# A change to a kernel

A Trainium2 kernel in raw Bass. Each change is traced through the code before it is run; then its result is given, and at the end why.

## The inputs

From the reference program:

~~~python
kernel_name = 'mk_seq_postln_d2_jaxref_r8_a54be9'
~~~

The reference program's inputs, by name, type and shape:

~~~text
L0_attn_x: float32 [2, 512, 512]
L0_attn_wq: float32 [512, 4096]
L0_attn_wk: float32 [512, 1024]
L0_attn_wv: float32 [512, 1024]
L0_attn_wo: float32 [4096, 512]
L0_ffn_W_gate: float32 [1376, 512]
L0_ffn_W_up: float32 [1376, 512]
L0_ffn_W_down: float32 [512, 1376]
L1_attn_Wq: float32 [512, 512]
L1_attn_Wk: float32 [512, 128]
L1_attn_Wv: float32 [512, 128]
L1_attn_Wo: float32 [512, 512]
L1_ffn_weight: float32 [512, 512]
L1_ffn_lora_A: float32 [8, 512, 16]
L1_ffn_lora_B: float32 [8, 16, 512]
L1_ffn_gw1: float32 [32, 512]
L1_ffn_gb1: float32 [32]
L1_ffn_ln_gamma: float32 [32]
L1_ffn_ln_beta: float32 [32]
L1_ffn_gw2: float32 [8, 32]
L1_ffn_gb2: float32 [8]
~~~

## The kernel

This version passes the check below. Parts that the changes do not touch are left out, as marked.

~~~python
from contextlib import ExitStack
import math
import numpy as np
import concourse.bass as bass
from concourse import mybir
from concourse.alu_op_type import AluOpType as ALU
F32 = mybir.dt.float32
F32R = mybir.dt.float32r
BF16 = mybir.dt.bfloat16
ACT = mybir.ActivationFunctionType
P = 128
BATCH, SEQ, D = 2, 512, 512
TOK = BATCH * SEQ
TILES = TOK // P
SEQ_TILES = SEQ // P
# ... lines 16 to 62 left out
        mm = pe.matmul(out, a, b, start=(n == 0), stop=(n == len(steps) - 1))
    mm.then_inc(done, 1)
def attention0(nc, t, x_T, weight_stream, x_rows, cos_T, sin_T, masks, ident_in, psum):
    ctx = ExitStack()
    with ctx:
        def sb(name, shape, dt=F32):
            return ctx.enter_context(nc.sbuf_tensor(name, shape, dt))
        sem = lambda name: ctx.enter_context(nc.semaphore(name))
# ... lines 71 to 98 left out
        gate = sb("gate", [P, 2])
        rows, ident = t["rows"], t["ident"]
# ... lines 101 to 118 left out
        y_ready, y_added = sem("y_ready"), sem("y_added")
# ... lines 120 to 192 left out
        def _(act):
# ... lines 194 to 236 left out
            def split_weight(i, n, kind, g, h):
# ... lines 238 to 244 left out
                count, stage = loads(i, n)
# ... lines 246 to 324 left out
        def _(pool):
# ... lines 326 to 351 left out
            def normalise(i, s):
                width = key_tiles(s % 4)[1] * P
# ... lines 354 to 363 left out
        def _(dve):
# ... lines 365 to 391 left out
            def mask_rows(i, s):
                width = key_tiles(s % 4)[1] * P
# ... lines 394 to 407 left out
            def normalise(i, s):
                invert(i, s)
                dve.wait_ge(inv_done, SLOTS * i + s + 1)
                width = key_tiles(s % 4)[1] * P
# ... lines 412 to 461 left out
            def add_output(i, s, last):
                row = rows[:, (s // 4) % 2 * SEQ_TILES + s % 4, :]
# ... lines 464 to 508 left out
        def _(pe):
            def project(i, a, steps=(0, 3 * KC), arriving=False):
# ... lines 511 to 519 left out
                for n in range(*steps):
# ... lines 521 to 523 left out
                    mm = pe.matmul(ps_a[a % 2][:, :], w[hi][:, k, :], part[:, k, cols], start=(n == 0),
# ... lines 525 to 536 left out
            def scores(i, s):
                u, qt = divmod(s, 4)
                first, count = key_tiles(qt)
                keys = slice(first * P, (first + count) * P)
                at = slice(qt * P, (qt + 1) * P)
                for pair in range(2):
                    if s >= 1:
                        pe.wait_ge(masked, GROUP0 * (SLOTS * i + s - 1) + 2 * pair + 2)
                    for h in (2 * pair, 2 * pair + 1):
# ... lines 546 to 548 left out
                        for n, (q, k) in enumerate(steps):
                            mm = pe.matmul(ps_s[pair][:, (h % 2) * 2 * P:((h % 2) * 2 + count) * P], q[:, u % 2, h, at],
                                           k[:, u % 2, keys], start=(n == 0), stop=(n == 2))
                    mm.then_inc(scored, 1)
            def turn_probs(i, s, last):
                pe.wait_ge(probs_done, GROUP0 * (SLOTS * i + s + 1))
                for kb in range(key_tiles(s % 4)[1]):
# ... lines 556 to 558 left out
                    for h in range(GROUP0):
                        mm = pe.transpose(ps_t[kb][:, h * P:(h + 1) * P], probs[:, s % 2, h, kb * P:(kb + 1) * P],
                                          ident[:, :])
                    mm.then_inc(pT_ready, 1)
            def apply_probs(i, s):
                u, qt = divmod(s, 4)
                g, b = divmod(u, 2)
                first, count = key_tiles(qt)
# ... lines 567 to 630 left out
def layout0(inputs):
# ... lines 632 to 637 left out
    def add(pair, n):
# ... lines 639 to 661 left out
F_TILES = -(-F0 // P)
class Norm:
    def __init__(self, ctx, nc, name, rows, ident, eps, eps_set, transposed=True):
        sb = lambda n, shape: ctx.enter_context(nc.sbuf_tensor(f"{name}_{n}", shape, F32))
        sem = lambda n: ctx.enter_context(nc.semaphore(f"{name}_{n}"))
        self.rows, self.ident = rows, ident
# ... lines 668 to 671 left out
        self.eps, self.eps_set = eps, eps_set
# ... lines 673 to 684 left out
    def root(self, act, t):
        act.wait_ge(self.var_done, t + 1)
        act.activation(self.deviation[:, t:t + 1], self.mean_var[:, t, 1:2], ACT.Sqrt,
                       bias=self.eps[:, 0:1]).then_inc(self.sqrt_done, 1)
    def scale(self, dve, t):
# ... lines 690 to 694 left out
    def turn(self, pe, t):
# ... lines 696 to 698 left out
        for k in range(KC):
            mm = pe.transpose(self.banks[t % 2][:, k * P:(k + 1) * P], self.rows[:, t, k * P:(k + 1) * P], self.ident[:, :])
# ... lines 701 to 726 left out
    def on_scalar(self, act, transposed=True):
        act.wait_ge(self.eps_set, 1)
        act.wait_ge(self.var_done, TILES)
        act.activation(self.deviation[:, :], self.mean_var[:, :, 1], ACT.Sqrt,
                       bias=self.eps[:, 0:1]).then_inc(self.sqrt_done, 1)
# ... lines 732 to 735 left out
    def on_tensor(self, pe, tiles=range(TILES)):
        for t in tiles:
# ... lines 738 to 740 left out
            for k in range(KC):
                mm = pe.transpose(self.banks[t % 2][:, k * P:(k + 1) * P], self.rows[:, t, k * P:(k + 1) * P],
                                  self.ident[:, :])
            mm.then_inc(self.turned, 1)
class Ahead:
    def __init__(self, nc, at, weights_at, banks, sems):
# ... lines 747 to 751 left out
        width = D + 2 * D // 4
# ... lines 753 to 761 left out
        self.weight_in, self.w_hi_done, self.w_lo_done, self.constants_in, self.y_ready, self.y_added = sems
# ... lines 763 to 768 left out
def feed_forward0(nc, t, weight_stream, w_qkv, cos_in, sin_in, mask_in, psum):
    ctx = ExitStack()
    with ctx:
        def sb(name, shape, dt=F32):
            return ctx.enter_context(nc.sbuf_tensor(name, shape, dt))
        sem = lambda name: ctx.enter_context(nc.semaphore(name))
        rows = t["rows"]
        next_at = aligned(nc.sbuf_base)
        hT = sb("f0_hT", [P, F_TILES, 2, TOK], F32R)
# ... lines 778 to 786 left out
        norm = t["norms"][0].attach(psum[6:8], xT_hi, xT_lo)
# ... lines 788 to 795 left out
        y_ready, y_added = ahead.y_ready, ahead.y_added
# ... lines 797 to 821 left out
        def _(act):
# ... lines 823 to 826 left out
            def gates(f):
# ... lines 828 to 892 left out
        def _(pe):
# ... lines 894 to 906 left out
            for tile in range(TILES):
                if tile >= 2:
                    pe.wait_ge(y_added, tile - 1)
# ... lines 910 to 914 left out
def layout_ffn0(inputs):
    pad = F_TILES * P - F0
    blocks = []
    up, gate = (np.pad(inputs[n], ((0, pad), (0, 0))).T.reshape(KC, P, F_TILES, P).transpose(2, 1, 0, 3)
# ... lines 919 to 940 left out
TURNED_WIDTH = (SEQ, SEQ, 2 * P)
# ... lines 942 to 952 left out
PARTS_AFTER = {0: [], 1: [], 2: [0], 3: [1], 4: [2], 5: [3, 4], 6: [5], 7: [6]}
EXPERTS, RANK, GATE_H = 8, 16, 32
LORA = EXPERTS * RANK
# ... lines 956 to 962 stand in the diff
    with ctx:
        def sb(name, shape, dt=F32):
            return ctx.enter_context(nc.sbuf_tensor("a1_" + name, shape, dt))
        sem = lambda name: ctx.enter_context(nc.semaphore("a1_" + name))
        rows, ident = t["rows"], t["ident"]
        def over(name, shape, at, dt=F32):
            return nc.alloc_sbuf_tensor_at("f1_" + name, shape, dt, offset=at)
# ... lines 970 to 975 left out
        kT_at = aligned(nc.sbuf_base)
# ... lines 977 to 1008 left out
        side_raw = over("side_raw", [P, KC, SIDE], staged_at)
        b_raw = over("b_raw", [P, D], staged_at + 4 * KC * SIDE)
        main_raw = [over(f"main_raw{n}", [P, 2, D], xT_at + 4 * (2 * pT_size + n * 2 * D)) for n in range(2)]
# ... lines 1012 to 1035 stand in the diff
        shift = over_by("shift", [P, TILES])
        names, at = {}, 0
        for name, width in SMALL.items():
            names[name] = small[:, at:at + width]
            at += width
        norm = t["norms"][1]
        norm2 = t["norms"][2].attach(psum[4:6], xT_hi, xT_lo)
        last = t["norms"][3]
# ... lines 1044 to 1050 stand in the diff
        tok_done = sem("tok_done")
        part_ready, part_hi, part_lo = sem("part_ready"), sem("part_hi"), sem("part_lo")
        v_hi_done, v_lo_done = sem("v_hi_done"), sem("v_lo_done")
        stack_in = [sem(f"stack_in{n}") for n in range(2)]
# ... lines 1055 to 1059 left out
        inv_done, low_read, summed, finished = sem("inv_done"), sem("low_read"), sem("summed"), sem("finished")
        out_turned, out_hi, out_lo = sem("out_turned"), sem("out_hi"), sem("out_lo")
        y_ready, y_added = sem("y_ready"), sem("y_added")
        side_in, main_in = sem("side_in"), sem("main_in")
        side_hi_done, side_lo_done = sem("side_hi_done"), sem("side_lo_done")
        main_hi_done, main_lo_done = sem("main_hi_done"), sem("main_lo_done")
        side_ready, low_copied, h_copied = sem("side_ready"), sem("low_copied"), sem("h_copied")
        step_done, var_ready, dev_done, gap_ready, share_done = (sem("step_done"), sem("var_ready"), sem("dev_done"),
# ... lines 1068 to 1073 stand in the diff
        block = ctx.enter_context(nc.Block())
        def weight_block(k):
            return wo_hi[:, k % KC, :], wo_lo[:, k % KC, :], staged[:, k % 2, 0:D]
        def part_tiles(j):
            kind, n = TURNS[j]
            bank = ps_part[j % 2]
            if kind == "q":
                cols = slice(n * P, (n + 1) * P)
                return (qT_hi[:, :, cols], qT_lo[:, :, cols], bank[:, :].rearrange("p (k c) -> p k c", k=KC))
            cols = slice(n * SEQ, (n + 1) * SEQ)
# ... lines 1084 to 1086 left out
        def maxima_before(qt):
            return ROW_TILES.index(qt) + 1
# ... lines 1089 to 1091 left out
        def _(sp):
# ... lines 1093 to 1110 left out
            sp.wait_ge(pads_set, 1)
# ... lines 1112 to 1116 left out
            for u in range(2, UNITS1):
# ... lines 1118 to 1125 left out
                if u == KV1 + 1:
                    sp.dma_start(small[:, :], small_in).then_inc(main_in, 16)
# ... lines 1128 to 1134 left out
        def _(act):
# ... lines 1136 to 1155 left out
            def exps(s):
                h = s % GROUP1
                for qt in ROW_TILES:
                    act.wait_ge(max_done, SEQ_TILES * s + maxima_before(qt))
                    act.activation(row_probs(s, qt), row_probs(s, qt), ACT.Exp, bias=neg_max[:, h, qt:qt + 1],
                                   scale=-1.0).then_inc(exp_done, 1)
            def high_turned(s):
# ... lines 1163 to 1166 left out
                for piece in (1, 2):
                    width = TURNED_WIDTH[piece]
                    act.wait_ge(pT_ready, PIECES * s + piece + 1)
                    act.activation(pT_hi[:, s % 2, piece, 0:width], ps_t[piece][:, 0:width], ACT.Copy).then_inc(pT_hi_done, 1)
# ... lines 1171 to 1184 left out
            act.wait_ge(pads_set, 3)
# ... lines 1186 to 1199 left out
                    high_values(u + 1)
            def high_out(tile):
                act.wait_ge(out_turned, tile + 1)
                act.activation(outT_hi[:, :, tile * P:(tile + 1) * P], out_bank(tile), ACT.Copy).then_inc(out_hi, 1)
# ... lines 1204 to 1209 stand in the diff
                               scale=last.inv_deviation[:, tile:tile + 1]).then_inc(last.normed, 1)
            for tile in range(4):
                high_out(tile)
            act.wait_ge(main_in, 48)
# ... lines 1214 to 1218 left out
            for tile in range(TILES):
                if tile >= 2:
                    if tile == 2:
                        act.wait_ge(main_lo_done, KC)
                    norm2.high(act, tile - 2)
                if tile >= 3:
                    low_rows(tile - 3)
# ... lines 1226 to 1240 stand in the diff
                act.activation(low_T_hi[:, part * 512:(part + 1) * 512], ps_low[part][:, :], ACT.Copy).then_inc(low_hi_done, 1)
            for tile in range(TILES):
                last.root(act, tile)
                if tile >= 1:
# ... lines 1245 to 1247 left out
        def _(pool):
            def weights(ks):
                for k in ks:
                    hi, lo, raw = weight_block(k)
                    pool.wait_ge(w_hi_done, k + 1)
                    pool.tensor_tensor(lo, raw, hi.bitcast(F32), ALU.subtract).then_inc(w_lo_done, 1)
            pool.memset(k_stack[:, :, :, :].bitcast(F32), 0.0).then_inc(pads_set, 1)
            pool.memset(v_now[:, :, :, :].bitcast(F32), 0.0).then_inc(pads_set, 1)
            pool.wait_ge(pads_set, 2)
            pool.memset(v_now[:, :, :, HALF + ONE_AT:HALF + ONE_AT + 1].bitcast(F32), 1.0).then_inc(pads_set, 1)
            for tile in range(TILES):
                pool.wait_ge(sin_done, 4 * (tile + 1))
                pool.tensor_tensor(q_tok[:, tile, :], by_cos[:, 0:D], by_sin[:, 0:D], ALU.add).then_inc(tok_done, 1)
                pool.tensor_tensor(k_tok[:, tile, :], by_cos[:, D:], by_sin[:, D:], ALU.add).then_inc(tok_done, 1)
            def low_values(u):
                pool.wait_ge(v_hi_done, u + 1)
                at = v_now[:, u % 2, :, HALF:HALF + 2 * HD1]
                pool.tensor_tensor(at[:, :, HD1:2 * HD1], v_tok[:, u, :, :], at[:, :, 0:HD1].bitcast(F32),
                                   ALU.subtract).then_inc(v_lo_done, 1)
            def low_turned(s):
# ... lines 1268 to 1272 left out
                pool.tensor_tensor(pT_lo[:, s % 2, 0, :], pT_raw[:, s % 2, :], pT_hi[:, s % 2, 0, :].bitcast(F32),
                                   ALU.subtract).then_inc(pT_lo_pool, 1)
            def finish(n):
# ... lines 1276 to 1279 left out
                pool.tensor_tensor(o_tok[:, b * SEQ_TILES:(b + 1) * SEQ_TILES, at:at + PAIR_ROWS].rearrange(
                    "p t (h d) -> p t h d", d=HD1), o_sum[:, :, :, :],
                                   inv_sum[:, :, :].rearrange("p t (h a) -> p t h a", a=1).broadcast_to(
                                       [P, SEQ_TILES, 2, HD1]), ALU.mult).then_inc(finished, 1)
            def side_weight(k):
# ... lines 1285 to 1287 left out
                pool.tensor_tensor(side_lo[:, k, :], side_raw[:, k, :], side_hi[:, k, :].bitcast(F32),
                                   ALU.subtract).then_inc(side_lo_done, 1)
# ... lines 1290 to 1292 left out
            for s in range(SLOTS1 + 2):
# ... lines 1294 to 1296 left out
                if s % 2 == 1 and s >= 3:
                    finish((s - 3) // 2)
                if h == 2 and 2 <= u + 1 < UNITS1:
                    low_values(u + 1)
                if SIDE_SLOT <= s < SIDE_SLOT + KC:
                    side_weight(s - SIDE_SLOT)
            pool.memset(ones[:, :], 1.0).then_inc(ones_set, 1)
            for k in range(KC):
                pool.wait_ge(main_hi_done, k + 1)
                pool.tensor_tensor(main_lo[:, k, :], main_raw[k // 2][:, k % 2, :], main_hi[:, k, :].bitcast(F32),
                                   ALU.subtract).then_inc(main_lo_done, 1)
            pool.wait_ge(main_hi_done, KC + 1)
            pool.tensor_tensor(b_lo[:, :], b_raw[:, :], b_hi[:, :].bitcast(F32), ALU.subtract).then_inc(main_lo_done, 1)
        @block.vector
        def _(dve):
            ahead.add_row(dve, rows, norm, TILES - 1)
            norm.scale(dve, TILES - 1)
            dve.wait_ge(constants_in, 48)
            def rotate(tile):
# ... lines 1316 to 1321 left out
                for source, n, at in ((q_in, HEADS1, 0), (k_in, KV1, D)):
                    out = by_cos[:, at:at + n * HD1].rearrange("p (h d) -> p h d", d=HD1)
                    dve.tensor_tensor(out, source, c.rearrange("p (a d) -> p a d", a=1).broadcast_to([P, n, HD1]),
                                      ALU.mult).then_inc(cos_done, 1)
                    out = by_sin[:, at:at + n * HD1].rearrange("p (h d) -> p h d", d=HD1)
                    for to, of in ((slice(0, half), slice(half, HD1)), (slice(half, HD1), slice(0, half))):
                        dve.tensor_tensor(out[:, :, to], source[:, :, of],
                                          s_[:, to].rearrange("p (a d) -> p a d", a=1).broadcast_to([P, n, half]),
                                          ALU.mult).then_inc(sin_done, 1)
            def low_part(j):
                dve.wait_ge(part_hi, j + 1)
                hi, lo, turned = part_tiles(j)
                dve.tensor_tensor(lo, turned, hi.bitcast(F32), ALU.subtract).then_inc(part_lo, 1)
# ... lines 1335 to 1344 left out
            def low_turned(s):
                for piece in (1, 2):
                    width = TURNED_WIDTH[piece]
                    dve.wait_ge(pT_hi_done, 2 * s + piece)
                    dve.tensor_tensor(pT_lo[:, s % 2, piece, 0:width], ps_t[piece][:, 0:width],
                                      pT_hi[:, s % 2, piece, 0:width].bitcast(F32), ALU.subtract).then_inc(pT_lo_dve, 1)
            def join(n):
# ... lines 1352 to 1355 left out
                dve.reciprocal(inv_sum[:, :, :], turned[:, :, :, ONE_AT]).then_inc(inv_done, 1)
# ... lines 1357 to 1359 left out
                dve.tensor_tensor(o_sum[:, :, :, :], turned[:, :, :, 0:HD1], o_sum[:, :, :, :], ALU.add).then_inc(summed, 1)
            for tile in range(TILES):
                rotate(tile)
                if tile < 2:
                    norm.split_low(dve, TILES - 2 + tile)
# ... lines 1365 to 1377 left out
                    join((s - 3) // 2)
            steps = [0]
            def step(instruction):
# ... lines 1381 to 1390 stand in the diff
                dve.tensor_tensor(outT_lo[:, :, at], out_bank(tile), outT_hi[:, :, at].bitcast(F32),
                                  ALU.subtract).then_inc(out_lo, 1)
            def add_output(tile):
                dve.wait_ge(y_ready, tile + 1)
                dve.tensor_tensor(rows[:, tile, :], ps_y[tile % 2][:, :], rows[:, tile, :], ALU.add).then_inc(y_added, 1)
# ... lines 1396 to 1404 stand in the diff
                dve.reciprocal(last.inv_deviation[:, one], last.deviation[:, one]).then_inc(last.inv_done, 1)
# ... lines 1406 to 1415 stand in the diff
                    norm2.split_low(dve, tile - 2)
                if tile >= 3:
                    gate_rows(tile - 3)
# ... lines 1419 to 1488 stand in the diff
                dve.tensor_tensor(low_T_lo[:, cols], ps_low[part][:, :], low_T_hi[:, cols].bitcast(F32),
                                  ALU.subtract).then_inc(low_lo_done, 1)
            for tile in range(TILES):
                dve.wait_ge(sum_ready, tile + 1)
                dve.tensor_tensor(rows[:, tile, :], ps_main[tile % AHEAD][:, :], rows[:, tile, :], ALU.add).then_inc(sum_added, 1)
# ... lines 1494 to 1500 left out
        def _(pe):
            def turn_part(j):
# ... lines 1503 to 1511 left out
                for k, piece in enumerate(pieces):
                    mm = pe.transpose(ps_part[j % 2][:, k * P:(k + 1) * P], piece, ident[:, :])
                mm.then_inc(part_ready, 1)
            def scores(s):
# ... lines 1516 to 1518 left out
                for piece, tiles in enumerate(((3,), (2, 0), (1,))):
                    if s >= 1:
                        pe.wait_ge(max_done, SEQ_TILES * (s - 1) + maxima_before(tiles[-1]))
                    for n, qt in enumerate(tiles):
                        at = SCORES_AT[qt][1]
                        mm = pe.matmul(ps_s[piece][:, at:at + (qt + 1) * P],
# ... lines 1525 to 1527 left out
                    mm.then_inc(scored, 1)
            def turn(s):
                pe.wait_ge(exp_done, SEQ_TILES * (s + 1))
                for piece, tiles in enumerate(((0,), (1, 3), (2,))):
# ... lines 1532 to 1536 left out
                    for kb in tiles:
                        for qt in range(kb, SEQ_TILES):
                            at = TURNED_AT[kb][1] + (qt - kb) * P
                            mm = pe.transpose(ps_t[piece][:, at:at + P], row_probs(s, qt)[:, kb * P:(kb + 1) * P], ident[:, :])
                    mm.then_inc(pT_ready, 1)
            def apply(s):
# ... lines 1543 to 1550 left out
                for kb in KEY_TILES:
                    piece, at = TURNED_AT[kb]
                    width = SEQ - kb * P
                    for part in (pT_hi, pT_lo):
                        mm = pe.matmul(ps_o[:, kb * P:SEQ], v_now[:, u % 2, kb, window:window + P],
# ... lines 1556 to 1560 left out
            def turn_output(n):
# ... lines 1562 to 1564 left out
                for j in range(SEQ_TILES):
                    mm = pe.transpose(ps_turn[:, j * P:(j + 1) * P], oT_now[:, j * P:(j + 1) * P], ident[:, :])
                mm.then_inc(o_turned, 1)
            pe.wait_ge(w_lo_done, KC)
            for tile in range(TILES):
# ... lines 1570 to 1579 left out
                if tile == 2:
                    pe.wait_ge(ahead.y_added, TILES)
# ... lines 1582 to 1584 left out
            pe.wait_ge(norm.lo_done, TILES)
# ... lines 1586 to 1601 left out
            def turn_out(tile):
# ... lines 1603 to 1605 left out
                for k in range(KC):
                    mm = pe.transpose(ps_out[tile % 2][:, k * P:(k + 1) * P], o_tok[:, tile, k * P:(k + 1) * P],
                                      ident[:, :])
                mm.then_inc(out_turned, 1)
            def project_out(tile):
                pe.wait_ge(out_lo, tile + 1)
                if tile >= 2:
                    pe.wait_ge(y_added, tile - 1)
                at = slice(tile * P, (tile + 1) * P)
                three(pe, ps_y[tile % 2][:, :], [(outT_hi[:, k, at], outT_lo[:, k, at], wo_hi[:, k, :], wo_lo[:, k, :])
                                                 for k in range(KC)], y_ready)
            def side(tile):
                pe.wait_ge(norm2.lo_done, tile + 1)
                if tile >= 2:
                    pe.wait_ge(low_copied, tile - 1)
                at = slice(tile * P, (tile + 1) * P)
                three(pe, ps_side[tile % 2][:, 0:SIDE], [(xT_hi[:, k, at], xT_lo[:, k, at], side_hi[:, k, :], side_lo[:, k, :])
                                                         for k in range(KC)], side_ready)
            def main(tile):
                at = slice(tile * P, (tile + 1) * P)
                for k in range(KC):
# ... lines 1627 to 1632 stand in the diff
                    mm = pe.matmul(ps_main[tile % AHEAD][:, :], a[:, at], b[:, :], start=False, stop=(a is low_T_lo))
                mm.then_inc(sum_ready, 1)
            pe.wait_ge(max_done, SEQ_TILES * SLOTS1)
            turn_out(0)
# ... lines 1637 to 1643 left out
            for tile in range(TILES):
# ... lines 1645 to 1647 left out
                if tile == 3:
                    pe.wait_ge(side_lo_done, KC)
                if tile >= 3:
                    side(tile - 3)
# ... lines 1652 to 1682 stand in the diff
                main(tile)
                low_rank(tile)
def layout1(inputs):
    qkv = np.concatenate([inputs["L1_attn_Wq"], inputs["L1_attn_Wk"], inputs["L1_attn_Wv"]], 1)
    return {"weights_qkv1": qkv.reshape(KC, P, D + 2 * KV1 * HD1), "weights_o1": inputs["L1_attn_Wo"].reshape(KC, P, D)}
def tables1():
    inv = (1.0 / 500000.0 ** (np.arange(0, HD1, 2, dtype=np.float32) / HD1)).astype(np.float32)
    ang = np.arange(SEQ, dtype=np.float32)[:, None] * inv[None, :]
    tile = lambda a: np.ascontiguousarray(a.astype(np.float32).reshape(SEQ_TILES, P, HD1).transpose(1, 0, 2))
    q, k = np.arange(P)[:, None], np.arange(P)[None, :]
    mask = np.concatenate([np.zeros((P, SEQ - P)), np.where(k <= q, 0, MASKED)], 1).astype(np.float32)
    return {"cos1": tile(np.concatenate([np.cos(ang), np.cos(ang)], 1)),
            "sin1": tile(np.concatenate([-np.sin(ang), np.sin(ang)], 1)), "mask1": mask}
def layout_ffn1(inputs):
# ... lines 1697 to 1707 stand in the diff
        ident = ctx.enter_context(nc.sbuf_tensor("identity", [P, P], F32))
        psum = [ctx.enter_context(nc.psum_tensor(f"bank{n}", [P, 512], F32)) for n in range(8)]
        x_stage = rows[:, :, :].rearrange("p t d -> p (t d)").rearrange("p (k c) -> p k c", k=KC)
        eps = ctx.enter_context(nc.sbuf_tensor("eps", [P, 1], F32))
        eps_set = ctx.enter_context(nc.semaphore("eps_set"))
        norms = [Norm(ctx, nc, f"n{n}", rows, ident, eps, eps_set, transposed=n < 3) for n in range(4)]
        t = {"rows": rows, "ident": ident, "x_stage": x_stage, "norms": norms, "eps": eps, "eps_set": eps_set}
        attention0(nc, t, a["x_T"], a["weights0"], a["x_rows"], a["cos0"], a["sin0"], a["mask0"], a["ident"], psum)
        sem = lambda name: ctx.enter_context(nc.semaphore(name))
        t["ahead_sems"] = ([sem(f"a1_weight_in{k}") for k in range(KC)], sem("a1_w_hi_done"), sem("a1_w_lo_done"),
                           sem("a1_constants_in"), sem("f0_y_ready"), sem("f0_y_added"))
        feed_forward0(nc, t, a["weights_f0"], a["weights_qkv1"], a["cos1"], a["sin1"], a["mask1"], psum)
        attention1(nc, t, a["weights_o1"],
                   a["weights_f1"], a["lora_b"], a["small_f1"], out, psum)
def kernel(**inputs):
    from concourse import bacc
    from concourse.bass_utils import run_bass_kernel_spmd
    inputs = {k: np.asarray(v) for k, v in inputs.items()}
    arrays = {**layout0(inputs), **tables0(), **layout_ffn0(inputs), **layout1(inputs), **tables1(), **layout_ffn1(inputs)}
    arrays = {k: np.ascontiguousarray(v) for k, v in arrays.items()}
# ... lines 1728 to 1733 left out
~~~

## The check

Each version is built for the chip and then run in the instruction-level simulator with its race detector on. The run must end, and the outputs must be finite and agree with the reference within bounds. A version can fail by a data race, a semaphore race, a deadlock, NaN or inf, wrong values, a read of memory that it has not written, or a refusal by the build. The simulator fills memory that was never written with NaN and refuses most reads of bytes that still belong to an earlier tile.

## Change 1, to the kernel above

~~~diff
--- before.py
+++ after.py
@@ -956,7 +956,7 @@
 CAPACITY = int(3.0 * TOK / EXPERTS)
 ALPHA = 1.0 / RANK
 SIDE = 256
-SMALL = {"gb1": GATE_H, "gamma": GATE_H, "beta": GATE_H, "gw2": EXPERTS * GATE_H, "gb2": EXPERTS, "index": EXPERTS}
+SMALL = {"gb1": GATE_H, "gamma": GATE_H, "beta": GATE_H, "gw2": 4 * EXPERTS, "gb2": EXPERTS, "index": EXPERTS}
 AHEAD = 6
 def attention1(nc, t, w_o, w_f1, lora_b_in, small_in, result, psum):
     ctx = ExitStack()
@@ -1012,24 +1012,25 @@
         main_hi, main_lo = (over(f"main_{n}", [P, KC, D], stack_at + 4 * KC * D * i, F32R) for i, n in enumerate(("hi", "lo")))
         b_hi, b_lo = (over(f"b_{n}", [P, D], pT_raw_at + 4 * D * i, F32R) for i, n in enumerate(("hi", "lo")))
         low_T_hi, low_T_lo = (over(f"low_T_{n}", [P, TOK], k_tok_at + 4 * TOK * i, F32R) for i, n in enumerate(("hi", "lo")))
-        products = over("products", [P, TILES, EXPERTS, GATE_H], kT_at)
         small = sb("small", [P, sum(SMALL.values())])
         low = sb("low", [P, TILES, LORA])
         h = sb("h", [P, TILES, GATE_H])
-        squares = sb("squares", [P, TILES, GATE_H])
+        hT = sb("hT", [P, 2, P])
         taken = [by_at]
         def over_by(name, shape, dt=F32):
             at = taken[0]
             taken[0] = aligned(at + 4 * math.prod(shape[1:]))
             return over(name, shape, at, dt)
-        mean, var, dev, gap, total = (over_by(n, [P, TILES]) for n in ("mean", "var", "dev", "gap", "total"))
+        dev, gap, total = (over_by(n, [P, TILES]) for n in ("dev", "gap", "total"))
+        h_stats = over_by("h_stats", [P, TILES, 6])
+        h_moments = over_by("h_moments", [P, TILES, 2])
         gates = over_by("gates", [P, TILES, EXPERTS])
         top = over_by("top", [P, TILES, 8])
         top_index = over_by("top_index", [P, TILES, 8], mybir.dt.uint32)
         top_at = over_by("top_at", [P, TILES, 8])
         share = over_by("share", [P, 2, TILES])
         chosen = over_by("chosen", [P, 2, TILES, EXPERTS])
-        count = over_by("count", [P, 2, EXPERTS])
+        count = over_by("count", [P, 2, 2, EXPERTS])
         allowed = over_by("allowed", [P, 2, EXPERTS])
         weight = over_by("weight", [P, 2, TILES, EXPERTS])
         ones = over_by("ones", [P, P])
@@ -1044,7 +1045,10 @@
         ps_q, ps_kv, ps_part = psum[2:4], psum[6:8], psum[4:6]
         ps_s, ps_t, ps_o, ps_turn = psum[0:3], psum[3:6], psum[6], psum[7]
         ps_out, ps_y, ps_side = psum[0:2], psum[2:4], psum[6:8]
-        ps_main, ps_count, ps_low = psum[0:6], psum[6], psum[6:8]
+        ps_main, ps_low = psum[0:6], psum[6:8]
+        ps_hT = [psum[1][:, 0:P], psum[6][:, 0:P]]
+        ps_gates = [psum[1][:, P:P + 4 * EXPERTS], psum[6][:, P:P + 4 * EXPERTS]]
+        ps_count = psum[6][:, 2 * P:2 * P + 2 * EXPERTS]
         constants_in, weight_in, w_hi_done, w_lo_done = ahead.constants_in, ahead.weight_in, ahead.w_hi_done, ahead.w_lo_done
         pads_set = sem("pads_set")
         qkv_ready, cos_done, sin_done, v_done = sem("qkv_ready"), sem("cos_done"), sem("sin_done"), sem("v_done")
@@ -1068,6 +1072,7 @@
                                                                  sem("gap_ready"), sem("share_done"))
         ones_set, count_ready, counted, weighted = sem("ones_set"), sem("count_ready"), sem("counted"), sem("weighted")
         low_turned_done, low_hi_done, low_lo_done = sem("low_turned"), sem("low_hi_done"), sem("low_lo_done")
+        h_done, hT_ready, hT_done, gates_ready = sem("h_done"), sem("hT_ready"), sem("hT_done"), sem("gates_ready")
         sum_ready, sum_added, stored = sem("sum_ready"), sem("sum_added"), sem("stored")
         shifted = sem("shifted")
         half = HD1 // 2
@@ -1204,6 +1209,13 @@
             def low_rows(tile):
                 act.wait_ge(h_copied, tile + 1)
                 act.activation(low[:, tile, :], ps_side[tile % 2][:, GATE_H:GATE_H + LORA], ACT.Copy).then_inc(low_copied, 1)
+            def gate_root(tile):
+                act.wait_ge(var_ready, tile + 1)
+                act.activation(dev[:, tile:tile + 1], h_moments[:, tile, 1:2], ACT.Sqrt,
+                               bias=norm.eps[:, 0:1]).then_inc(dev_done, 1)
+            def turned_gates(part):
+                act.wait_ge(hT_ready, part + 1)
+                act.activation(hT[:, part, :], ps_hT[part], ACT.Relu).then_inc(hT_done, 1)
             def scale_last(tile):
                 act.wait_ge(shifted, tile + 1)
                 act.activation(rows[:, tile, :], rows[:, tile, :], ACT.Identity, bias=shift[:, tile:tile + 1],
@@ -1226,15 +1238,19 @@
                 if tile + 4 < TILES:
                     high_out(tile + 4)
                 norm2.root(act, tile)
+                if tile >= 3:
+                    gate_root(tile - 3)
             norm2.high(act, TILES - 2)
             low_rows(TILES - 3)
+            turned_gates(0)
+            gate_root(TILES - 3)
             norm2.high(act, TILES - 1)
             low_rows(TILES - 2)
+            gate_root(TILES - 2)
             low_rows(TILES - 1)
-            act.wait_ge(var_ready, 1)
-            act.activation(dev[:, :], var[:, :], ACT.Sqrt, bias=norm.eps[:, 0:1],
-                           scale=1.0 / GATE_H).then_inc(dev_done, 1)
-            act.wait_ge(gap_ready, 1)
+            gate_root(TILES - 1)
+            turned_gates(1)
+            act.wait_ge(gap_ready, 2)
             act.activation(share[:, 1, :], gap[:, :], ACT.Exp).then_inc(share_done, 1)
             for part in range(2):
                 act.wait_ge(low_turned_done, part + 1)
@@ -1381,10 +1397,10 @@
                 steps[0] += 1
                 instruction.then_inc(step_done, 1)
                 dve.wait_ge(step_done, steps[0])
-            def each_tile(name):
-                return names[name].rearrange("p (a c) -> p a c", a=1).broadcast_to([P, TILES, SMALL[name]])
-            def each_column(ap, n):
-                return ap.rearrange("p (t a) -> p t a", a=1).broadcast_to([P, TILES, n])
+            def each_of(ap, n, width):
+                return ap.rearrange("p (a c) -> p a c", a=1).broadcast_to([P, n, width])
+            def each_column(ap, width, n):
+                return ap.rearrange("p (t a) -> p t a", a=1).broadcast_to([P, n, width])
             def low_out(tile):
                 at = slice(tile * P, (tile + 1) * P)
                 dve.wait_ge(out_hi, tile + 1)
@@ -1396,9 +1412,6 @@
                 dve.wait_ge(y_added, tile + 1)
                 norm2.take(dve, tile)
                 norm2.moments(dve, tile)
-            def gate_rows(tile):
-                dve.wait_ge(side_ready, tile + 1)
-                dve.tensor_copy(h[:, tile, :], ps_side[tile % 2][:, 0:GATE_H]).then_inc(h_copied, 1)
             def shift_last(tile):
                 one = slice(tile, tile + 1)
                 dve.wait_ge(last.sqrt_done, tile + 1)
@@ -1406,10 +1419,45 @@
                 dve.wait_ge(last.inv_done, tile + 1)
                 dve.scalar_tensor_tensor(shift[:, one], last.mean_var[:, tile, 0:1], -1.0, last.inv_deviation[:, one],
                                          ALU.mult, ALU.mult).then_inc(shifted, 1)
+            def gate_rows(tile):
+                dve.wait_ge(side_ready, tile + 1)
+                dve.tensor_tensor(h[:, tile, :], ps_side[tile % 2][:, 0:GATE_H], names["gb1"], ALU.add).then_inc(h_copied, 1)
+                dve.wait_ge(h_copied, tile + 1)
+                step(dve.bn_stats(h_stats[:, tile, :], h[:, tile, :]))
+                dve.bn_aggr(h_moments[:, tile, :], h_stats[:, tile, :]).then_inc(var_ready, 1)
+            def gate_scale(tile):
+                dve.wait_ge(dev_done, tile + 1)
+                step(dve.reciprocal(dev[:, tile:tile + 1], dev[:, tile:tile + 1]))
+                step(dve.tensor_scalar(h[:, tile, :], h[:, tile, :], h_moments[:, tile, 0:1], dev[:, tile:tile + 1],
+                                       ALU.subtract, ALU.mult))
+                step(dve.tensor_tensor(h[:, tile, :], h[:, tile, :], names["gamma"], ALU.mult))
+                dve.tensor_tensor(h[:, tile, :], h[:, tile, :], names["beta"], ALU.add).then_inc(h_done, 1)
+            def choose(part):
+                tiles = range(4 * part, 4 * part + 4)
+                some = slice(4 * part, 4 * part + 4)
+                dve.wait_ge(gates_ready, part + 1)
+                step(dve.tensor_tensor(gates[:, some, :], ps_gates[part].rearrange("p (t e) -> p t e", e=EXPERTS),
+                                       each_of(names["gb2"], 4, EXPERTS), ALU.add))
+                for tile in tiles:
+                    found = dve.max(top[:, tile, :], gates[:, tile, :])
+                step(found)
+                for tile in tiles:
+                    found = dve.max_index(top_index[:, tile, :], top[:, tile, :], gates[:, tile, :])
+                step(found)
+                step(dve.tensor_copy(top_at[:, some, :], top_index[:, some, :]))
+                dve.tensor_tensor(gap[:, some], top[:, some, 1], top[:, some, 0], ALU.subtract).then_inc(gap_ready, 1)
+                for n in range(2):
+                    found = dve.tensor_tensor(chosen[:, n, some, :], each_column(top_at[:, some, n], EXPERTS, 4),
+                                              each_of(names["index"], 4, EXPERTS), ALU.is_equal)
+                step(found)
+                dve.tensor_reduce(count[:, part, :, :].rearrange("p n e -> p (n e)"),
+                                  chosen[:, :, some, :].rearrange("p n t e -> p n e t"), mybir.AxisListType.X,
+                                  ALU.add).then_inc(count_ready, 1)
             low_out(0)
             join(PAIRS1 - 1)
             for tile in range(1, 4):
                 low_out(tile)
+            dve.wait_ge(main_in, 48)
             for tile in range(TILES):
                 add_output(tile)
                 if tile >= 2:
@@ -1419,70 +1467,41 @@
                 if tile + 4 < TILES:
                     low_out(tile + 4)
                 norm2.scale(dve, tile)
+                if tile >= 3:
+                    gate_scale(tile - 3)
             norm2.split_low(dve, TILES - 2)
             gate_rows(TILES - 3)
+            choose(0)
+            gate_scale(TILES - 3)
             norm2.split_low(dve, TILES - 1)
             gate_rows(TILES - 2)
+            gate_scale(TILES - 2)
             gate_rows(TILES - 1)
-            dve.wait_ge(main_in, 48)
-            dve.wait_ge(h_copied, TILES)
-            step(dve.tensor_tensor(h[:, :, :], h[:, :, :], each_tile("gb1"), ALU.add))
-            step(dve.tensor_reduce(mean[:, :], h[:, :, :], mybir.AxisListType.X, ALU.add))
-            step(dve.tensor_scalar(mean[:, :], mean[:, :], 1.0 / GATE_H, None, ALU.mult))
-            step(dve.tensor_tensor(h[:, :, :], h[:, :, :], each_column(mean[:, :], GATE_H), ALU.subtract))
-            step(dve.tensor_tensor(squares[:, :, :], h[:, :, :], h[:, :, :], ALU.mult))
-            dve.tensor_reduce(var[:, :], squares[:, :, :], mybir.AxisListType.X, ALU.add).then_inc(var_ready, 1)
-            dve.wait_ge(dev_done, 1)
-            step(dve.reciprocal(dev[:, :], dev[:, :]))
-            step(dve.tensor_tensor(h[:, :, :], h[:, :, :], each_column(dev[:, :], GATE_H), ALU.mult))
-            step(dve.tensor_tensor(h[:, :, :], h[:, :, :], each_tile("gamma"), ALU.mult))
-            step(dve.tensor_tensor(h[:, :, :], h[:, :, :], each_tile("beta"), ALU.add))
-            step(dve.tensor_scalar(h[:, :, :], h[:, :, :], 0.0, None, ALU.max))
-            for e in range(EXPERTS):
-                row = names["gw2"][:, e * GATE_H:(e + 1) * GATE_H].rearrange("p (a c) -> p a c", a=1)
-                mult = dve.tensor_tensor(products[:, :, e, :], h[:, :, :], row.broadcast_to([P, TILES, GATE_H]), ALU.mult)
-            step(mult)
-            step(dve.tensor_reduce(gates[:, :, :].rearrange("p t e -> p (t e)"),
-                                   products[:, :, :, :].rearrange("p t e c -> p (t e) c"),
-                                   mybir.AxisListType.X, ALU.add))
-            step(dve.tensor_tensor(gates[:, :, :], gates[:, :, :], each_tile("gb2"), ALU.add))
-            for tile in range(TILES):
-                found = dve.max(top[:, tile, :], gates[:, tile, :])
-            step(found)
-            for tile in range(TILES):
-                found = dve.max_index(top_index[:, tile, :], top[:, tile, :], gates[:, tile, :])
-            step(found)
-            step(dve.tensor_copy(top_at[:, :, :], top_index[:, :, :]))
-            dve.tensor_tensor(gap[:, :], top[:, :, 1], top[:, :, 0], ALU.subtract).then_inc(gap_ready, 1)
-            for n in range(2):
-                found = dve.tensor_tensor(chosen[:, n, :, :], each_column(top_at[:, :, n], EXPERTS), each_tile("index"),
-                                          ALU.is_equal)
-            step(found)
-            dve.tensor_reduce(count[:, :, :].rearrange("p n e -> p (n e)"),
-                              chosen[:, :, :, :].rearrange("p n t e -> p n e t"), mybir.AxisListType.X,
-                              ALU.add).then_inc(count_ready, 1)
+            gate_scale(TILES - 1)
+            choose(1)
             dve.wait_ge(share_done, 1)
             step(dve.tensor_scalar(total[:, :], share[:, 1, :], 1.0, None, ALU.add))
             step(dve.reciprocal(share[:, 0, :], total[:, :]))
             step(dve.tensor_tensor(share[:, 1, :], share[:, 1, :], share[:, 0, :], ALU.mult))
+            for n in range(2):
+                found = dve.tensor_tensor(weight[:, n, :, :], chosen[:, n, :, :], each_column(share[:, n, :], EXPERTS, TILES),
+                                          ALU.mult)
+            step(found)
             dve.wait_ge(counted, 1)
-            step(dve.tensor_scalar(allowed[:, :, :].rearrange("p n e -> p (n e)"), ps_count[:, 0:2 * EXPERTS],
+            step(dve.tensor_scalar(allowed[:, :, :].rearrange("p n e -> p (n e)"), ps_count,
                                    float(CAPACITY), ALPHA, ALU.is_le, ALU.mult))
             for n in range(2):
-                found = dve.tensor_tensor(weight[:, n, :, :], chosen[:, n, :, :], each_column(share[:, n, :], EXPERTS),
+                found = dve.tensor_tensor(weight[:, n, :, :], weight[:, n, :, :], each_of(allowed[:, n, :], TILES, EXPERTS),
                                           ALU.mult)
-            step(found)
-            for n in range(2):
-                found = dve.tensor_tensor(weight[:, n, :, :], weight[:, n, :, :],
-                                          allowed[:, n, :].rearrange("p (a e) -> p a e", a=1).broadcast_to(
-                                              [P, TILES, EXPERTS]), ALU.mult)
             step(found)
             step(dve.tensor_tensor(weight[:, 0, :, :], weight[:, 0, :, :], weight[:, 1, :, :], ALU.add))
             dve.wait_ge(low_copied, TILES)
-            by_expert = low[:, :, :].rearrange("p t (e r) -> p (t e) r", r=RANK)
-            dve.tensor_tensor(by_expert, by_expert,
-                              weight[:, 0, :, :].rearrange("p t (e a) -> p (t e) a", a=1).broadcast_to(
-                                  [P, TILES * EXPERTS, RANK]), ALU.mult).then_inc(weighted, 1)
+            for part in range(2):
+                some = slice(4 * part, 4 * part + 4)
+                by_expert = low[:, some, :].rearrange("p t (e r) -> p (t e) r", r=RANK)
+                dve.tensor_tensor(by_expert, by_expert,
+                                  weight[:, 0, some, :].rearrange("p t (e a) -> p (t e) a", a=1).broadcast_to(
+                                      [P, 4 * EXPERTS, RANK]), ALU.mult).then_inc(weighted, 1)
             for part in range(2):
                 dve.wait_ge(low_hi_done, part + 1)
                 cols = slice(part * 512, (part + 1) * 512)
@@ -1627,6 +1646,13 @@
                     for a, b in ((xT_hi, main_hi), (xT_hi, main_lo), (xT_lo, main_hi)):
                         pe.matmul(ps_main[tile % AHEAD][:, :], a[:, k, at], b[:, k, :],
                                   start=(k == 0 and a is xT_hi and b is main_hi), stop=False)
+            def turn_gates(part):
+                pe.wait_ge(h_done, 4 * part + 4)
+                pe.transpose(ps_hT[part], h[:, 4 * part:4 * part + 4, :].rearrange("p t c -> p (t c)"),
+                             ident[:, :]).then_inc(hT_ready, 1)
+            def gate(part):
+                pe.wait_ge(hT_done, part + 1)
+                pe.matmul(ps_gates[part], hT[:, part, :], names["gw2"], start=True, stop=True).then_inc(gates_ready, 1)
             def low_rank(tile):
                 at = slice(tile * P, (tile + 1) * P)
                 for a, b in ((low_T_hi, b_hi), (low_T_hi, b_lo), (low_T_lo, b_hi)):
@@ -1652,31 +1678,38 @@
                 if tile + 4 < TILES:
                     turn_out(tile + 4)
             pe.wait_ge(main_lo_done, KC)
+            turn_gates(0)
             main(0)
             norm2.turn(pe, TILES - 2)
             side(TILES - 3)
-            main(1)
+            gate(0)
+            pe.wait_ge(y_added, TILES)
+            main(2)
             norm2.turn(pe, TILES - 1)
             side(TILES - 2)
-            pe.wait_ge(y_added, TILES)
-            main(2)
+            main(3)
             side(TILES - 1)
-            for tile in range(3, AHEAD):
-                main(tile)
-            pe.wait_ge(h_copied, TILES)
+            main(4)
+            pe.wait_ge(low_copied, TILES - 1)
+            turn_gates(1)
+            gate(1)
+            main(5)
+            pe.wait_ge(ones_set, 1)
+            for part in range(2):
+                pe.wait_ge(count_ready, part + 1)
+                mm = pe.matmul(ps_count, ones[:, :], count[:, part, :, :].rearrange("p n e -> p (n e)"),
+                               start=(part == 0), stop=(part == 1))
+            mm.then_inc(counted, 1)
+            main(1)
             pe.wait_ge(low_copied, TILES)
-            pe.wait_ge(ones_set, 1)
-            pe.wait_ge(count_ready, 1)
-            pe.matmul(ps_count[:, 0:2 * EXPERTS], ones[:, :], count[:, :, :].rearrange("p n e -> p (n e)"),
-                      start=True, stop=True).then_inc(counted, 1)
-            pe.wait_ge(weighted, 1)
             for part in range(2):
+                pe.wait_ge(weighted, part + 1)
                 for j in range(4):
                     mm = pe.transpose(ps_low[part][:, j * P:(j + 1) * P], low[:, 4 * part + j, :], ident[:, :])
                 mm.then_inc(low_turned_done, 1)
             pe.wait_ge(main_lo_done, KC + 1)
-            pe.wait_ge(low_lo_done, 2)
             for tile in range(AHEAD):
+                pe.wait_ge(low_lo_done, tile // 4 + 1)
                 low_rank(tile)
             for tile in range(AHEAD, TILES):
                 pe.wait_ge(sum_added, tile - AHEAD + 1)
@@ -1697,11 +1730,15 @@
     low = inputs["L1_ffn_lora_A"].transpose(1, 0, 2).reshape(D, LORA)
     pad = np.zeros((D, SIDE - GATE_H - LORA), np.float32)
     w = np.concatenate([inputs["L1_ffn_weight"].T, inputs["L1_ffn_gw1"].T, low, pad], 1)
-    small = np.concatenate([inputs["L1_ffn_gb1"], inputs["L1_ffn_ln_gamma"], inputs["L1_ffn_ln_beta"],
-                            inputs["L1_ffn_gw2"].reshape(-1), inputs["L1_ffn_gb2"],
-                            np.arange(EXPERTS, dtype=np.float32)])
+    gw2 = np.zeros((4, GATE_H, 4, EXPERTS), np.float32)
+    for n in range(4):
+        gw2[n, :, n, :] = inputs["L1_ffn_gw2"].T
+    row = lambda v: np.broadcast_to(v, (P, v.size))
+    small = np.concatenate([row(inputs["L1_ffn_gb1"]), row(inputs["L1_ffn_ln_gamma"]), row(inputs["L1_ffn_ln_beta"]),
+                            gw2.reshape(P, 4 * EXPERTS), row(inputs["L1_ffn_gb2"]),
+                            row(np.arange(EXPERTS, dtype=np.float32))], 1)
     return {"weights_f1": w.reshape(KC, P, D + SIDE), "lora_b": inputs["L1_ffn_lora_B"].reshape(LORA, D),
-            "small_f1": np.ascontiguousarray(np.broadcast_to(small, (P, small.size)))}
+            "small_f1": np.ascontiguousarray(small)}
 def program(nc, a, out):
     with ExitStack() as ctx:
         rows = ctx.enter_context(nc.sbuf_tensor("rows", [P, TILES, D], F32))
~~~

### Trace

1. The diff, in order.
- `SMALL["gw2"]` goes from 256 to 32 columns, so `small` is 144 wide.
- `products` and `squares` go. `hT` [P, 2, P], `h_stats` and `h_moments` arrive, and `count` gains a part axis.
- `ps_hT` and `ps_gates` sit in banks 1 and 6 (columns 0:128 and 128:160). `ps_count` is bank 6, columns 256:272.
- New semaphores are `h_done`, `hT_ready`, `hT_done`, `gates_ready`.
- ScalarE gains `gate_root` and `turned_gates`, and waits `gap_ready` 2.
- VectorE gains per-tile `gate_scale` and per-half `choose`, and its per-tile `gate_rows` does more; `weighted` is incremented twice.
- TensorE gains `turn_gates` and `gate`, a reordered `main`, and a count accumulated over two matmuls.
- The host packs a block-diagonal gw2.

2. Packing. Widths are 32+32+32+32+8+8 = 144, equal to `sum(SMALL.values())`. The transpose of `h[:, 4*part:4*part+4, :]` puts row t*32+c on the partition. `gw2[n, :, n, :] = gw2.T` gives row n*32+c, column n*8+e. So `ps_gates` column t*8+e holds the sum over c of relu(h)*gw2[e, c]. K=128, M=128, N=32, fp32 on both sides. Values match the old product and reduce.

3. Space. `squares` (8*32*4 = 1024 bytes) is replaced by `hT` (1024 bytes), and `small` shrinks from 1472 to 576 bytes. The overlay at `by_at` grows by 192+64+64-64 = 256 bytes before rounding. Its limit is in left-out lines; the growth is small.

4. Normalisation. `bn_stats` then `bn_aggr` yields mean and variance in `h_moments[:, tile, 0:2]`. `gate_root` takes sqrt(var + eps), so dropping `scale=1.0 / GATE_H` agrees with a mean variance. `bn_stats` reads `h` after `dve.wait_ge(h_copied, tile + 1)`. The aggregate follows `step`. `gate_scale` waits `dev_done` tile+1, which follows `var_ready` tile+1. The same-engine read-after-write hazard of the Trainium skill's VectorE page is covered by these waits.

5. Is gw2 loaded before use? VectorE's `dve.wait_ge(main_in, 48)` now precedes the tile loop, as ScalarE's does. TensorE reads gw2 only after `h_done` and `hT_done`, both downstream of that wait. The count of 48 is the one already used.

6. First half, bank 1. `turn_gates(0)` waits `h_done` 4. The loop's last `gate_scale` is of tile 4, so `h_done` reaches 5. Bank 1 was last `ps_out` for tile 7, whose readers end before `out_lo` 8, which `project_out(7)` waits. `gate(0)` waits `hT_done` 1. ScalarE reaches `turned_gates(0)` after `low_rows(5)`, which needs `side(5)`, issued before `gate(0)`. `choose(0)` waits `gates_ready` 1. No cycle forms.

7. Do the reordered mains overwrite something? `main(2)` and `main(3)` follow `y_added` 8. `main(4)` and `main(5)` follow `side(7)`, which waits `norm2.lo_done` 8, so banks 4 and 5 have been read. `main(1)` overwrites bank 1 after TensorE has waited `count_ready` 2, later than the `gates` read of `choose(0)`. These close.

8. Remaining side tiles. `side(6)` needs `lo_done` 7 and `low_copied` 5; `side(7)` needs 8 and 6. `split_low(7)` comes after `gate_scale(5)`, whose `dev_done` 6 comes from `gate_root(5)` before `norm2.high(7)`. That progresses.

9. Second half, bank 6. `pe.wait_ge(low_copied, TILES - 1)` is 7, so `low_rows(6)`, the last reader of `ps_side[0]`, is done, and it had itself waited `h_copied` 7. `turn_gates(1)` waits `h_done` 8, supplied after `gate_rows(7)` and `gate_root(7)`. `turned_gates(1)` reads bank 6 before `hT_done` 2, and `gate(1)` then writes it. `choose(1)` waits `gates_ready` 2 and reads `ps_gates[1]` in bank 6, all 128 partitions.

10. What may TensorE do during that read? After `gate(1)` it issues `main(5)` in bank 5, then `pe.wait_ge(ones_set, 1)`, then the count loop. For part 0 the wait is `pe.wait_ge(count_ready, part + 1)`, value 1. That value came from `choose(0)`, earlier than `gates_ready` 2. The matmul writes `ps_count`, bank 6, columns 256:272. Is any wait between this write and the `ps_gates[1]` read? The read's first successor signal to TensorE is `count_ready` 2, waited only for part 1. `ones_set` is from GpSimd. `gap_ready` 2 goes to ScalarE and TensorE does not wait on a result of it here. Nothing orders the pair.

11. Do disjoint columns save it? The Trainium skill's PSUM page says TensorE writing and VectorE reading one bank × quadrant at once raises `PSUM_COLLISION` even for disjoint columns, and tells authors to guard by bank. The kernel's other accesses are serialised by bank: `low_rows` waits `h_copied` although it reads other columns of `ps_side`. `main(5)` puts 12 matmuls of 512 columns in between, so overlap in time is unlikely. That is duration, not a semaphore, and an ordering-based detector would report it.

12. Does the count's `start=True` harm data? It clears bits only, and the gates group is finished. Part 1 then adds on the same columns with no other bank 6 matmul between. The sum over two halves equals the old count.

13. Shapes in `choose`: `each_column(top_at[:, some, n], EXPERTS, 4)` and `each_of(names["index"], 4, EXPERTS)` are both [P, 4, 8]. The weight forms are [P, 8, 8]. The reduce takes [P, 2, 8, 4] to [P, 16].

14. Tail. `ps_low[0]` in bank 6 is written after `weighted` 1, after the `ps_count` read. `ps_low[1]` in bank 7 follows `low_copied` 8. `low_rank` waits `low_lo_done` 1 for tiles 0 to 3 and 2 from tile 4. `share` waits `gap_ready` 2, with both halves written.

15. Weighing. Arithmetic, space and progress close. The one fault is the part-0 count matmul in bank 6 against VectorE's read of `ps_gates[1]`, unordered on every schedule. The doubt is whether the detector counts a bank conflict by ordering or by actual overlap. The likelier outcome is a reported PSUM bank race.

Verdict before the run: it fails with a data race (chance of passing: 41 in 100).

### Result

The version failed with a data race.

~~~text
PsumBankConflict: PSUM bank conflict (core 0): DVE READ(bank6) and the earlier PE WRITE(bank6) both use PSUM bank 6, partitions 0-31, and nothing orders them: the earlier instruction is PE instruction #6609 and engine DVE is only synchronized with PE instructions through #6596.
Prior Instruction I-12659 :  PE Matmult wait:S[a1_count_ready]>=1 out=[dt.float32@bank6_set+256:[[512, 128], [1, 16]]] in=[dt.float32@f1_count_6238_set:[[32, 128], [1, 16]], dt.float32@f1_ones_6241_set:[[128, 128], [1, 128]]] start_tensor_calc=True stop_tensor_calc=False tile_size=(128, 128) tile_position=(0, 0) 
Current Instruction I-9630 : DVE TensorTensor wait:S[a1_gates_ready]>=2 out=[dt.float32@f1_gates_6232_set+32:[[64, 128], [1, 32]]] in=[dt.float32@bank6_set+128:[[512, 128], [1, 32]], dt.float32@a1_small_set+128:[[144, 128], [0, 4], [1, 8]]] op=AluOpType.add  update:S[a1_step_done]++1
~~~

## Trying a fix

Step 10 found it. PE #6609 is the part-0 count matmul, 13 past #6596: gate(1), then main(5)'s twelve. Its `a1_count_ready` >= 1 comes from choose(0), so choose(1)'s VectorE read of bank 6, columns 128:160, stays unordered. The matmul must wait for 2.

~~~diff
--- before.py
+++ after.py
@@ -1697,5 +1697,5 @@
             pe.wait_ge(ones_set, 1)
             for part in range(2):
-                pe.wait_ge(count_ready, part + 1)
+                pe.wait_ge(count_ready, 2)
                 mm = pe.matmul(ps_count, ones[:, :], count[:, part, :, :].rearrange("p n e -> p (n e)"),
                                start=(part == 0), stop=(part == 1))
~~~

The second `count_ready` increment follows choose(1)'s read through `step`, so both count matmuls now follow that read. choose(1) needs only `gates_ready` 2 from gate(1), already issued, so no cycle forms; TensorE waited for 2 later anyway. Bank 1 and the later uses of bank 6 recount as ordered. What remains is a hidden fault in the overlay's space, the left-out lines or the gate values. Chance of passing: 88 in 100.

The patched version stopped with an error in the simulator.

~~~text
RuntimeError: Attempt to wait on semaphore #172 a1_sum_ready but uncleared and last updated by y_added
~~~

### A second try, on top of the first

The first fault is gone: the bank 6 conflict no longer shows, and another fault that it hid does. Semaphore #172, now `a1_sum_ready`, was last updated as `y_added`, without prefix: the one of `attention0`, which ended uncleared. The change creates `h_done`, `hT_ready`, `hT_done` and `gates_ready` just before `sum_ready`, moving it and the three semaphores behind it on by four; it likely moves past the last unused number. The repair must take back four semaphores. `out_lo`, `out_turned`, `out_hi` and `y_ready` have the same producer engines in the same order, VectorE, TensorE, ScalarE and TensorE. Each likely ends at 8: `low_out(7)` and `high_out(7)` come at tile 3, before `gate_scale(0)` and `turned_gates(0)`; the turns and projections precede `turn_gates(0)`. Counts therefore go on from `TILES`.

~~~diff
--- before.py
+++ after.py
@@ -1073,5 +1073,5 @@
         ones_set, count_ready, counted, weighted = sem("ones_set"), sem("count_ready"), sem("counted"), sem("weighted")
         low_turned_done, low_hi_done, low_lo_done = sem("low_turned"), sem("low_hi_done"), sem("low_lo_done")
-        h_done, hT_ready, hT_done, gates_ready = sem("h_done"), sem("hT_ready"), sem("hT_done"), sem("gates_ready")
+        h_done, hT_ready, hT_done, gates_ready = out_lo, out_turned, out_hi, y_ready
         sum_ready, sum_added, stored = sem("sum_ready"), sem("sum_added"), sem("stored")
         shifted = sem("shifted")
@@ -1215,5 +1215,5 @@
                                bias=norm.eps[:, 0:1]).then_inc(dev_done, 1)
             def turned_gates(part):
-                act.wait_ge(hT_ready, part + 1)
+                act.wait_ge(hT_ready, TILES + part + 1)
                 act.activation(hT[:, part, :], ps_hT[part], ACT.Relu).then_inc(hT_done, 1)
             def scale_last(tile):
@@ -1436,5 +1436,5 @@
                 tiles = range(4 * part, 4 * part + 4)
                 some = slice(4 * part, 4 * part + 4)
-                dve.wait_ge(gates_ready, part + 1)
+                dve.wait_ge(gates_ready, TILES + part + 1)
                 step(dve.tensor_tensor(gates[:, some, :], ps_gates[part].rearrange("p (t e) -> p t e", e=EXPERTS),
                                        each_of(names["gb2"], 4, EXPERTS), ALU.add))
@@ -1648,9 +1648,9 @@
                                   start=(k == 0 and a is xT_hi and b is main_hi), stop=False)
             def turn_gates(part):
-                pe.wait_ge(h_done, 4 * part + 4)
+                pe.wait_ge(h_done, TILES + 4 * part + 4)
                 pe.transpose(ps_hT[part], h[:, 4 * part:4 * part + 4, :].rearrange("p t c -> p (t c)"),
                              ident[:, :]).then_inc(hT_ready, 1)
             def gate(part):
-                pe.wait_ge(hT_done, part + 1)
+                pe.wait_ge(hT_done, TILES + part + 1)
                 pe.matmul(ps_gates[part], hT[:, part, :], names["gw2"], start=True, stop=True).then_inc(gates_ready, 1)
             def low_rank(tile):
~~~

The semaphore list is as long as before the change, so `sum_ready` and those behind it should get their old numbers. Each shared semaphore keeps one producer engine, whose later increments follow the counted ones, so no wait should race. The risk is a left-out use of the four that breaks the count of 8, or wrong values, since no comparison has yet been reached. Neither looks likely. Chance of passing: 87 in 100.

The patched version passed the check.

The run confirms both patches together; the patched version was not run on a chip. They cure both faults: the count really waits for the second half's read, and `sum_ready` no longer takes a stale number. The first gives up running the part-0 count during `choose(1)`. One wait for 2 before the loop would do as well. That the shared semaphores stood at 8 was a guess at left-out lines that the pass supports. That unused numbers ran out is also a guess, and the pass only agrees with it. The second try's "The repair must take back four semaphores" is too strict: the message complains of a number left "uncleared", so clearing it safely before its reuse would also answer it.

## Why change 1 failed

The deciding rule is that two engines on one bank × quadrant must be ordered, even at disjoint columns. It comes from the Trainium skill's PSUM page, and the message applies it. Before the change the gates were multiplied and reduced in SBUF, so VectorE read no gates from PSUM, and the one count matmul waited for the count of all tiles.

The second fault has its own rule: a semaphore number that a finished context gave up may still hold its old count, and a wait on it under a new name is refused unless it has been cleared. Before the change the kernel created four fewer semaphores, and the check accepted the numbers they took.

On a chip the skill says overlapping accesses raise `PSUM_COLLISION` and mostly return wrong data to the reader. Whether they overlap behind 12 matmuls is not run, and only timing prevents it.

The trace in hindsight. The forecast was right about the first failure. Steps 10 and 11 decided it: value 1 comes from the first half, and disjoint columns do not save the pair. Step 15 doubted whether the detector judges by ordering or by actual overlap; the words "nothing orders them" settle that. Step 3 rested on left-out lines for the overlay's limit, but its 256 bytes of growth recount correctly. Step 15 was wrong to call the bank race "The one fault". Step 1 listed the four new semaphores, but no step asked which numbers they push the later ones onto. The second patch took those four back.

To carry over. When one accumulation in a PSUM bank is split into parts, check that each part is ordered against every other engine's reads and writes of any column of that bank on the same quadrants, and not only after the part's own input. When a change adds semaphores, check as well whether they, or those created after them, fall on numbers that an earlier context left uncleared.
